# A change to a kernel

A Trainium2 kernel in Tile. Each change is traced through the code before it is run; then its result is given, and at the end why.

## The inputs

From the reference program:

~~~python
kernel_name = 'mk_metaformer_d2_conv_nchw256_4e482f'
~~~

The reference program's inputs, by name, type and shape:

~~~text
x: float32 [4, 256, 64, 64]
L0_conv_w_off: float32 [27, 256, 3, 3]
L0_conv_b_off: float32 [27]
L0_conv_w_conv: float32 [256, 256, 3, 3]
L0_ffn_U_i: float32 [256, 256]
L0_ffn_V_i: float32 [256, 256]
L0_ffn_b_i: float32 [256]
L0_ffn_U_f: float32 [256, 256]
L0_ffn_V_f: float32 [256, 256]
L0_ffn_b_f: float32 [256]
L0_ffn_U_c: float32 [256, 256]
L0_ffn_V_c: float32 [256, 256]
L0_ffn_b_c: float32 [256]
L0_ffn_U_o: float32 [256, 256]
L0_ffn_V_o: float32 [256, 256]
L0_ffn_b_o: float32 [256]
L1_conv_w: float32 [256, 3]
L1_conv_gamma: float32 [256]
L1_conv_beta: float32 [256]
L1_conv_running_mean: float32 [256]
L1_conv_running_var: float32 [256]
L1_ffn_U_i: float32 [256, 256]
L1_ffn_V_i: float32 [256, 256]
L1_ffn_b_i: float32 [256]
L1_ffn_U_f: float32 [256, 256]
L1_ffn_V_f: float32 [256, 256]
L1_ffn_b_f: float32 [256]
L1_ffn_U_c: float32 [256, 256]
L1_ffn_V_c: float32 [256, 256]
L1_ffn_b_c: float32 [256]
L1_ffn_U_o: float32 [256, 256]
L1_ffn_V_o: float32 [256, 256]
L1_ffn_b_o: float32 [256]
~~~

## The kernel

This version passes the check below. Parts that the changes do not touch are left out, as marked.

~~~python
from contextlib import ExitStack
import numpy as np
import concourse.bass as bass
import concourse.tile as tile
from concourse import bass_isa, mybir
from concourse._compat import with_exitstack
from concourse.bass import ds
from concourse.masks import make_identity
F32 = mybir.dt.float32
I32 = mybir.dt.int32
AF = mybir.ActivationFunctionType
ALU = mybir.AluOpType
AX = mybir.AxisListType
PSUM = bass.MemoryType.PSUM
DRAM = bass.MemoryType.DRAM
P = 128
B, C, H, W = 4, 256, 64, 64
T = H * W
NC = C // P
K = 9
NOM = 27
R = H // 2
NTILE = 2 * W
OC = 8
NB = 8
RING = 40
TX, TY = W + 3, H + 4
NENT = TX * TY
WARM = 16
FIRST = 2
TOL = 2e-6
def inv_sqrt(nc, pool, v, n):
    y = pool.tile([P, n], F32, name="nwy", tag=f"nwy{n}")
    t = pool.tile([P, n], F32, name="nwt", tag=f"nwt{n}")
    nc.vector.tensor_scalar(y.bitcast(I32), v.bitcast(I32), -0.5, float(0x5F3759DF), ALU.mult, ALU.add)
    for _ in range(3):
        nc.vector.tensor_mul(t, y, y)
        nc.vector.scalar_tensor_tensor(t, t, -0.5, v, ALU.mult, ALU.mult)
        nc.vector.scalar_tensor_tensor(y, t, 1.5, y, ALU.add, ALU.mult)
    return y
def row_stats(nc, pool, xs, eps, out=None):
    n = sum(x.shape[1] for x in xs)
    st = pool.tile([P, n, 6], F32, name="st", tag=f"st{n}")
    i = 0
    for x in xs:
        for j in range(x.shape[1]):
            nc.vector.bn_stats(st[:, i], x[:, j])
            i += 1
    return norm_of(nc, pool, st, eps, out)
def norm_of(nc, pool, st, eps, out=None):
    n = st.shape[1]
    s = pool.tile([P, n], F32, name="lns", tag=f"lns{n}")
    d = pool.tile([P, n], F32, name="lnd", tag=f"lnd{n}")
    v = pool.tile([P, n], F32, name="lnv", tag=f"lnv{n}")
    low = pool.tile([P, n], F32, name="low", tag=f"low{n}")
# ... lines 56 to 67 left out
def normalize(nc, out, x, rs, low, j, f=AF.Identity):
    nc.scalar.activation(out, x, f, scale=rs[:, j : j + 1], bias=low[:, j : j + 1])
def prepare(tc, pools, const, wts_, x_in, table):
    after = pools["after"]
# ... lines 72 to 79 left out
    gr = sm.tile([P, 2, OC, 2 * K], F32, name="gr", tag="gr", bufs=1)
    first = sm.tile([P, 1], F32, name="first", tag="first", bufs=1)
    def borders():
        zero = vp.tile([P, 2 * C], F32, name="zero", tag="vt", bufs=3)
        nc.vector.memset(zero, 0.0)
        for i in range(B):
            tab = tabs[i]
            nc.sync.dma_start(tab[0], zero[:TY])
            nc.sync.dma_start(tab[TX - 1], zero[:TY])
            nc.sync.dma_start(tab[1, :, 0:C], zero[:TY, 0:C])
            nc.sync.dma_start(tab[TX - 2, :, C:], zero[:TY, C:])
            for y in (0, 1, TY - 2, TY - 1):
                nc.sync.dma_start(tab[1 : TX - 1, y, :], zero[: TX - 2])
    plan = pools["dram"].tile([NTILE // OC, P, 5, OC, K], F32, name="plan")
    om = {}
    count = []
    def turned(even, odd):
        pt = ps_ms.tile([P, 2, NC, P], F32, name="pt", tag=("ms", "ys")[len(count) % 2])
        count.append(0)
        for e, x in enumerate((even, odd)):
            for k in range(NC):
                nc.tensor.transpose(pt[:, e, k], x[:, k * P : (k + 1) * P], ident)
        xt = cm_p.tile([P, 2, NC, P], F32, name="xc", tag="cm")
        nc.scalar.copy(xt, pt)
        return xt
    def taps(z, xt):
        zp = ps_ac.tile([P, 2, K * NOM], F32, name="zp", tag="acc")
        for e in range(2):
            for k in range(NC):
                nc.tensor.matmul(
# ... lines 110 to 113 left out
                    stop=(e + k == NC),
                    skip_group_check=True,
                )
        nc.scalar.copy(z, zp)
    def offsets(c0, z, lo, hi):
        n = z.shape[2]
        todo = []
        for e in range(2):
            for ky in range(3):
                es = (e + ky + 1) % 2
                pick = {(0, 0): from_above, (1, 2): from_below}.get((e, ky), ident)
                for kx in range(3):
                    a, b = max(c0 - kx + 1, lo), min(c0 + n - kx + 1, hi)
                    for o in range(a // OC, (b - 1) // OC + 1):
                        p, q = max(a, o * OC), min(b, o * OC + OC)
                        if p < q:
                            todo.append((o, e, p, q, pick, es, kx, ky))
        last = {t[0]: i for i, t in enumerate(todo)}
        done = [o for o in last if (o + 1) * OC < c0 + n or (o + 1) * OC == W == c0 + n]
        for i, (o, e, p, q, pick, es, kx, ky) in enumerate(todo):
            if o not in om:
                om[o] = ps_tr.tile([P, 2, OC, NOM], F32, name="om", tag="tr")
                nc.tensor.matmul(
                    om[o].rearrange("p e c o -> p (e c o)"),
                    ones,
                    brow.rearrange("p c o -> p (c o)"),
                    start=True,
                    stop=False,
                    skip_group_check=True,
                )
            j, tap = p + kx - 1 - c0, 3 * kx + ky
            nc.tensor.matmul(
# ... lines 146 to 148 left out
                start=False,
                stop=(o in done and last[o] == i),
                skip_group_check=True,
            )
        return done
    def samples(o, om):
        w = stp.tile([P, 2, 5, OC, K], F32, name="made", tag="made")
        idx = w[:, :, 4].bitcast(I32)
        pos = sm.tile([P, 2, OC, 2 * K], F32, name="pos", tag="pos", bufs=1)
# ... lines 158 to 161 left out
        m = sm.tile([P, 2, OC, K], F32, name="m", tag="m", bufs=1)
        nc.scalar.activation(m, om[:, :, :, 2 * K :], AF.Sigmoid)
        nc.vector.tensor_scalar(pos, pos, -2.0, float(H), ALU.max, ALU.min)
        whole = sm.tile([P, 2, OC, 2 * K], I32, name="whole", tag="whole", bufs=1)
        nc.vector.tensor_copy(whole, pos)
        fl = sm.tile([P, 2, OC, 2 * K], F32, name="fl", tag="fl", bufs=1)
# ... lines 168 to 172 left out
        nc.vector.tensor_scalar(
            over[:, :, :, 0::2], fl[:, :, :, 0::2], float(TY * 2 * C), first, ALU.mult, ALU.add
        )
        nc.vector.scalar_tensor_tensor(
# ... lines 177 to 179 left out
        m1 = sm.tile([P, 2, OC, K], F32, name="m1", tag="m1", bufs=1)
# ... lines 181 to 187 left out
    def keep(o, w):
        for e in range(2):
            nc.sync.dma_start(plan[e * (W // OC) + o], w[:, e])
    def to_table(t0, e, x):
        n = x.shape[1]
        for i in range(B):
            rows = tabs[i, :, 2 + e : 2 + H : 2].rearrange("x y c -> y x c")
            own = x[i * R : (i + 1) * R]
            both = bass.AP(own.tensor, own.offset, [own.ap[0], [C, n - 1], [1, 2 * C]])
            nc.sync.dma_start(rows[:, t0 + 2 : t0 + 1 + n], both)
            nc.sync.dma_start(rows[:, t0 + 1 + n : t0 + 2 + n, 0:C], own[:, n - 1 : n])
            nc.gpsimd.dma_start(rows[:, t0 + 1 : t0 + 2, C:], own[:, 0:1])
    split = W - WARM
    GC = 4
# ... lines 202 to 205 left out
    N = len(groups)
    tiles_of, norms = {}, {}
    def load(g, engine):
        if g < N:
            c, n = groups[g][2:]
            tiles_of[g] = [gp.tile([P, n, C], F32, name="xb", tag="square") for _ in range(2)]
            for e, x in enumerate(tiles_of[g]):
                engine.dma_start(x, x_in[:, e * W + c : e * W + c + n])
    def stats(g):
        if g < N:
            xs, n = tiles_of[g], groups[g][3]
            rs, low = row_stats(nc, sm, xs, 1e-6)
            norms[g] = [(x[:, j], rs, low, e * n + j) for j in range(n) for e, x in enumerate(xs)]
    def norm(g, n):
        for x, rs, low, j in norms[g][:n]:
            normalize(nc, x, x, rs, low, j)
        del norms[g][:n]
# ... lines 223 to 225 left out
    nc.sync.dma_start(gr, grid[0])
    nc.sync.dma_start(first, grid[1])
    borders()
    stats(0)
# ... lines 230 to 233 left out
    for g, (lo, hi, c, n) in enumerate(groups):
# ... lines 235 to 237 left out
        for j in range(n):
            nxt = tiles_of[g] if j + 1 < n else tiles_of.get(g + 1)
            if g + 1 < N:
                norm(g + 1, -(-2 * groups[g + 1][3] // n))
            now = xt
            if nxt is not None:
                xt = turned(*(x[:, (j + 1) % n] for x in nxt))
            taps(z[:, :, j], now)
            if j == 0 and summed is not None:
                ready += offsets(*summed)
        summed = (c, z, lo, hi)
        del tiles_of[g]
        if g + 1 < N and groups[g + 1][3] == GC:
            for e in range(2):
                to_table(groups[g + 1][2], e, tiles_of[g + 1][e])
# ... lines 253 to 262 left out
class InOrder:
    def __init__(self, tc):
        self.tc, self.last = tc, {}
    def __call__(self, ins):
        i = ins.ins
        if i.engine in self.last:
            self.tc.add_manual_dep(
                i,
                self.last[i.engine],
                mybir.DependencyInfo(mybir.DependencyClass.NoSync, mybir.DependencyReason.DATA),
                reason="in order",
            )
        self.last[i.engine] = i.name
class Ordered:
    class Engine:
        def __init__(self, engine, after):
            self.engine, self.after = engine, after
        def __getattr__(self, name):
            op = getattr(self.engine, name)
            def told(*args, **kw):
                ins = op(*args, **kw)
                self.after(ins)
                return ins
            return told
    def __init__(self, nc, after):
        self.nc = nc
        for e in ("tensor", "vector", "scalar", "gpsimd", "sync"):
            setattr(self, e, Ordered.Engine(getattr(nc, e), after))
    def __getattr__(self, name):
        return getattr(self.nc, name)
def lstm_weights(nc, pool, U, V, bias, tag="", late=lambda ins: None):
    Us = pool.tile([P, NC, 3, C], F32, name=f"Us{tag}")
    Vs = pool.tile([P, NC, 3, C], F32, name=f"Vs{tag}")
    bs = pool.tile([P, 3, NC], F32, name=f"bs{tag}")
    for g in range(3):
        late(nc.sync.dma_start(Us[:, :, g, :], U[g].rearrange("(k p) m -> p k m", p=P)))
        late(nc.sync.dma_start(Vs[:, :, g, :], V[g].rearrange("(k p) m -> p k m", p=P)))
        with nc.allow_non_contiguous_dma(reason="256 numbers"):
            late(nc.sync.dma_start(bs[:, g, :], bias[g].rearrange("(m p) -> p m", p=P)))
    return Us, Vs, bs
GATES = (2, 0, 1)
SHARED = ((2, 0), (1,))
def project(nc, G, Us, x, shared=SHARED):
    for gs in shared:
        for g in gs:
            for m in range(NC):
                for k in range(NC):
                    nc.tensor.matmul(
                        G[g][:, m],
                        Us[:, k, g, m * P : (m + 1) * P],
                        x[:, k],
                        start=(g == gs[0] and m == 0 and k == 0),
                        stop=False,
                        skip_group_check=True,
                    )
def project_two(nc, G, Us, x, half):
    todo = [(g, m, k) for g in GATES for m in range(NC) for k in range(NC)]
    for g, m, k in todo[half * len(todo) // 2 : (half + 1) * len(todo) // 2]:
        nc.tensor.matmul(
            G[g][:, m],
            Us[:, k, g, m * P : (m + 1) * P],
            x[:, :, k],
            start=(m == 0 and k == 0),
            stop=False,
            skip_group_check=True,
        )
def recur(nc, G, Vs, h, shared=SHARED):
    for gs in shared:
        for g in gs:
            for m in range(NC):
                for k in range(NC):
                    nc.tensor.matmul(
# ... lines 335 to 337 left out
                        start=False,
                        stop=(g == gs[-1] and m == NC - 1 and k == NC - 1),
                        skip_group_check=True,
                    )
def update(nc, pool, shape, G, bs, h, cell, out):
    tg = pool.tile(shape, F32, name="tg", tag="tg")
    ti = pool.tile(shape, F32, name="ti", tag="ti")
    to = pool.tile(shape, F32, name="to", tag="to")
    hc = pool.tile(shape, F32, name="hc", tag="hc")
    th = pool.tile(shape, F32, name="th", tag="th")
    nc.vector.tensor_mul(hc, h, cell)
    for t, g, f in ((tg, 2, AF.Tanh), (ti, 0, AF.Sigmoid)):
        for m in range(NC):
            nc.scalar.activation(t[:, m], G[g][:, m], f, bias=bs[:, g, m : m + 1])
    nc.vector.tensor_mul(tg, tg, ti)
    nc.vector.tensor_add(cell, hc, tg)
    for m in range(NC):
        nc.scalar.activation(to[:, m], G[1][:, m], AF.Sigmoid, bias=bs[:, 1, m : m + 1])
    nc.scalar.activation(th, cell, AF.Tanh)
    nc.vector.tensor_mul(out, to, th)
def segments(x):
    return x.rearrange("p k (i r) -> p k i r", i=B)
ORDER = [*range(NTILE - WARM, NTILE), *range(NTILE)]
def shift(nc, to, guess):
    to, guess = segments(to), segments(guess)
    nc.vector.memset(to[:, :, :, 0:1], 0.0)
    nc.vector.tensor_copy(to[:, :, :, 1:R], guess[:, :, :, 0 : R - 1])
class Spare:
    def __init__(self):
        self.todo = {}
    def give(self, engine, slot, us, do, room=lambda: True):
        self.todo.setdefault(engine, []).append((slot, us, do, room))
    def run(self, engine, slot, us, late=6):
        left = self.todo.get(engine, [])
        n = 0
        while n < len(left):
            ready, cost, do, room = left[n]
            if ready <= slot and room() and (cost <= us + 0.3 or slot - ready > late):
                del left[n]
                us -= cost
                do(slot)
            else:
                n += 1
    def empty(self):
        return not any(self.todo.values())
def sample_and_recur(tc, pools, const, wconv, x_in, table, plan, x1, x2, weights, cnt, gate):
    nc = Ordered(tc.nc, pools["after"])
# ... lines 385 to 392 left out
    give = spare.give
    PAIRS = NTILE * K // 2
    STEPS = len(ORDER)
    AHEAD = 5
    def place(n, k=1):
        return ring[:, n % RING : n % RING + k]
    chunk = {}
    def plan_of(c):
        if c not in chunk:
            chunk[c] = stp.tile([P, 5, OC, K], F32, name=f"used{c}", tag="used", bufs=3)
            nc.sync.dma_start(chunk[c], plan[c])
        return chunk[c]
    rounds = {}
    def gather(n):
        r = rounds[n] = {"units": [], "sq": [], "w": [], "v": []}
        for i in range(2):
# ... lines 409 to 413 left out
            sq = gp.tile([P, 4 * C], F32, name="square", tag="square")
# ... lines 415 to 419 left out
            )
            r["units"].append((q, kk))
            r["sq"].append(sq)
            r["w"].append([w[:, j, o, kk : kk + 1] for j in range(4)])
    def scale(n):
        r = rounds[n]
        for i in range(2):
            v = vp.tile([P, C], F32, name="v", tag="v", bufs=6)
            nc.scalar.activation(v, r["sq"][i][:, 0:C], AF.Copy, scale=r["w"][i][0])
            r["v"].append(v)
    def combine(n):
        r = rounds[n]
        for q in range(1, 4):
            for v, sq, w in zip(r["v"], r["sq"], r["w"]):
                nc.vector.scalar_tensor_tensor(v, sq[:, q * C : (q + 1) * C], w[q], v, ALU.mult, ALU.add)
    def turn(n):
        r = rounds[n]
        r["tr"] = ps_tr.tile([P, 2, NC, P], F32, name="tr", tag="tr")
        for i in range(2):
            for k in range(NC):
                nc.tensor.transpose(r["tr"][:, i, k], r["v"][i][:, k * P : (k + 1) * P], ident)
    def copy(n):
        r = rounds[n]
        r["vt"] = vp.tile([P, 2, NC, P], F32, name="vt", tag="vt", bufs=3)
        nc.scalar.copy(r["vt"], r["tr"])
    acc = {}
    def convolve(n, slot):
        r = rounds.pop(n)
        for i, (q, kk) in enumerate(r["units"]):
            p, j = divmod(q, 2)
            if (j, kk) == (0, 0):
                acc[p] = ps_ac.tile([P, 2, C], F32, name=f"acc{p}", tag="acc")
            for k in range(NC):
                nc.tensor.matmul(
# ... lines 454 to 456 left out
                    start=((j, kk, k) == (0, 0, 0)),
                    stop=(kk == K - 1 and k == NC - 1),
                    skip_group_check=True,
                )
            if (j, kk) == (1, K - 1):
                give("DVE", slot + 1, 0.0, lambda s, p=p: sampled(p, s))
    through = set(range(FIRST))
    def fetch(p):
        n = 2 * p
        if n < NTILE:
            assert n < RING or {n - RING, n - RING + 1} <= through
            nc.sync.dma_start(place(n, 2), x_in[:, ORDER[n] : ORDER[n] + 2])
        elif n % NB == 0:
            assert {*range(n - RING, n - RING + NB)} <= through
            nc.sync.dma_start(place(n, NB), x1[:, ORDER[n] : ORDER[n] + NB])
    sts = {}
    def stat(b):
        if b not in sts:
            sts[b] = [
                sm.tile([P, 2 * NB], F32, name=n, tag=f"{n}b", bufs=4) for n in ("su", "nm", "ss")
            ]
        return sts[b]
    def plus(x, a, b, j):
        su = stat(b)[0]
        nc.vector.scalar_tensor_tensor(x, x, 1.0, a, ALU.mult, ALU.add, accum_out=su[:, j : j + 1])
    def spread(n, k, b, j, slot):
        su, nm, ss = stat(b)
        nc.scalar.activation(nm[:, j : j + k], su[:, j : j + k], AF.Copy, scale=-1.0 / C)
        for i in range(k):
            c = slice(j + i, j + i + 1)
            sq = sm.tile([P, C], F32, name="sq", tag="sqb", bufs=1)
            nc.scalar.activation(sq, place(n + i)[:, 0], AF.Square, bias=nm[:, c], accum_out=ss[:, c])
        have[b] = have.get(b, 0) + k
        lo, hi = 0 if b < NTILE // NB else NB, 2 * NB if b >= 4 else NB
        parts = (lo, hi - 2, hi) if b == STEPS // NB + 1 else (lo, hi)
        for lo, hi in zip(parts, parts[1:]):
            if have[b] == hi - parts[0]:
                norms(b, lo, hi, slot + 1)
    have = {}
    def sampled(p, slot):
        x, a = place(2 * p, 2), acc.pop(p)
        b, j = divmod(2 * p, NB)
        for i in range(2):
            plus(x[:, i], a[:, i], b, j + i)
        nc.sync.dma_start(x1[:, ORDER[2 * p] : ORDER[2 * p] + 2], x)
        give("ACT", slot + 1, 1.5, lambda s: spread(2 * p, 2, b, j, s))
    eps = sm.tile([P, 2 * NB], F32, name="epsb", tag="epsb", bufs=1)
# ... lines 504 to 506 left out
    def norms(b, lo, hi, slot):
        _, nm, ss = stat(b)
        d, v, rs, low = (
            sm.tile([P, 2 * NB], F32, name=n, tag=f"{n}b{b}" if n in keep else f"{n}b", bufs=1 if n in keep else 3)[
                :, lo:hi
            ]
            for keep in (("rs", "low") if b < WARM // NB else (),)
            for n in ("d", "v", "rs", "low")
        )
        def newton():
            nc.vector.tensor_mul(d, rs, rs)
            nc.vector.scalar_tensor_tensor(d, d, -0.5, v, ALU.mult, ALU.mult)
            nc.vector.scalar_tensor_tensor(rs, d, 1.5, rs, ALU.add, ALU.mult)
        def first(slot):
            nc.vector.scalar_tensor_tensor(v, ss[:, lo:hi], 1.0 / C, eps[:, lo:hi], ALU.mult, ALU.add)
            nc.vector.tensor_scalar(
                rs.bitcast(I32), v.bitcast(I32), -0.5, float(0x5F3759DF), ALU.mult, ALU.add
            )
            newton()
            give("DVE", slot, 0.9, second)
        def second(slot):
            newton()
            newton()
            give("DVE", slot, 0.4, last)
        def last(slot):
            nc.vector.tensor_mul(low, nm[:, lo:hi], rs)
            if b < WARM // NB:
                normal[b] = rs, low
            if lo < NB:
                for p in range(FIRST // 2 if b == 0 else 0, NB // 2):
                    give("ACT", slot + 1 + 7 * p, 0.9, lambda s, p=p: normed(b, p, rs, low, s), room("xn", 2))
            if hi > NB:
                first = max(lo - NB, 0)
                at = slice(ORDER[(b - 2) * NB] + first, ORDER[(b - 2) * NB] + hi - NB)
                nc.vector.tensor_copy(gate.rs[:, at], rs[:, NB + first - lo :])
                nc.vector.tensor_copy(gate.low[:, at], low[:, NB + first - lo :])
                for p in range(first // 2, (hi - NB) // 2):
                    give(
                        "ACT",
                        slot + 2 + 3 * (p - first // 2),
# ... lines 547 to 549 left out
                    )
        give("DVE", slot, 0.9, first)
    taken = {"xn": 0, "y": 0, "ms": 0, "ys": 0, "cm": 0}
    def room(tag, n):
        return lambda: taken[tag] < n
    def normed(b, p, rs, low, slot):
        taken["xn"] += 1
        xn = yp.tile([P, 2, C], F32, name="xn", tag="xn")
        n = b * NB + 2 * p
        for i in range(2):
            normalize(nc, xn[:, i], place(n + i)[:, 0], rs, low, 2 * p + i)
        if n < WARM:
            through.update((n, n + 1))
        give("PE", slot + 1, 0.44, lambda s: turned(n, xn, s), room("ys", 1))
    def turned(n, xn, slot):
        taken["ys"] += 1
        pt = ps_ms.tile([P, 2, NC, P], F32, name="xt", tag="ys")
        for i in range(2):
            for k in range(NC):
                nc.tensor.transpose(pt[:, i, k], xn[:, i, k * P : (k + 1) * P], ident)
        taken["xn"] -= 1
        give("ACT", slot + 1, 0.6, lambda s: kept(n, pt), room("cm", 6))
    cms = {}
    def kept(n, pt):
        taken["cm"] += 1
        cms[n] = cm_p.tile([P, 2, NC, P], F32, name="cm", tag="cm")
        nc.scalar.copy(cms[n], pt)
        taken["ys"] -= 1
    def styled(b, p, slot):
        taken["y"] += 1
        n = b * NB + 2 * p
        y = yp.tile([P, 2, 2, C], F32, name="y", tag="y")
        def one(i):
            t = ORDER[n + i]
            for q, f in enumerate((AF.Identity, AF.Square)):
                normalize(nc, y[:, q, i], place(n + i)[:, 0], gate.rs, gate.low, t, f)
        def other(slot):
            one(1)
            through.update((n, n + 1))
            if n + 4 < STEPS:
                pending.append(y)
                give("DVE", slot + 1, 1.25, lambda s: lanes(y, s))
            else:
                give("PE", slot + 1, 1.88, lambda s: summed(y, n + 2 == STEPS, s))
                give("DVE", slot + 1, 0.75, lambda s: highest(y))
        one(0)
        give("ACT", slot, 1.15, other)
    def highest(y):
        nc.vector.tensor_max(gate.mx, gate.mx, y[:, 0])
        taken["y"] -= 1
    pending = []
    def lanes(y, slot):
        nc.vector.tensor_add(gate.lanes, gate.lanes, y)
        pending.pop()
        give("DVE", slot, 0.75, lambda s: highest(y))
    ys = []
    def summed(y, last, slot):
        assert not pending
        for x in (gate.lanes, y) if not ys else (y,):
            if not ys:
                ys.append(ps_ms.tile([B, 2, C], F32, name="ys", tag="ys"))
            for i in range(2):
                for q in range(2):
                    nc.tensor.matmul(
                        ys[0][:, q],
                        gate.own,
                        x[:, q, i],
                        start=(x is gate.lanes and i + q == 0),
                        stop=(last and i + q == 2),
                        skip_group_check=True,
                    )
        if last:
            give("DVE", slot + 1, 0.6, lambda s: nc.vector.tensor_copy(gate.sum, ys[0]))
    def step_slot(n):
        return START + (9 * n) // 2
    START = 52
    state = {}
    def begin():
        state["cell"] = st.tile(shape, F32, name="cell", tag="cell")
        state["cguess"] = st.tile(shape, F32, name="cguess", tag="cguess")
        state["hguess"] = st.tile(shape, F32, name="hguess", tag="hguess")
        state["h"] = st.tile(shape, F32, name="h", tag="h", bufs=3)
        state["hc"] = st.tile(shape, F32, name="hc", tag="hc")
        state["c"] = state["cguess"]
        for t in ("h", "cguess", "hc"):
            nc.vector.memset(state[t], 0.0)
    G = {}
    def project_part(n, gs):
        cm = cms[n - n % 2][:, n % 2]
        if gs == SHARED[0]:
            ga = ps_a.tile([P, 2, NC, P], F32, name="ga", tag="ga")
            G[n] = {gs[0]: ga[:, 0], gs[1]: ga[:, 1]}
        else:
            G[n][gs[0]] = ps_b.tile([P, NC, P], F32, name="gb", tag="gb")
        project(nc, G[n], Us, cm, (gs,))
        if gs == SHARED[1] and n % 2:
            del cms[n - 1]
            taken["cm"] -= 1
    def gates_of(n, gs):
        for g, f in gs:
            name = {2: "tg", 0: "ti", 1: "to"}[g]
            state[name] = st.tile(shape, F32, name=name, tag=name)
            for m in range(NC):
                nc.scalar.activation(state[name][:, m], G[n][g][:, m], f, bias=bs[:, g, m : m + 1])
    def added(n, slot):
        h = state.pop(("h", n))
        taken["ms"] += 1
        ht = ps_ms.tile([P, C], F32, name="ht", tag="ms")
        for k in range(NC):
            nc.tensor.transpose(ht[:, k * P : (k + 1) * P], h[:, k], ident)
        def add(slot):
            b, j = divmod(n, NB)
            plus(place(n)[:, 0], ht, b + 2, NB + j)
            taken["ms"] -= 1
            if j == NB - 1:
                t0 = ORDER[n] - NB + 1
                nc.sync.dma_start(x2[:, t0 : t0 + NB], place(b * NB, NB))
            give("ACT", slot + 1, 0.9, lambda s: spread(n, 1, b + 2, NB + j, s))
        give("DVE", slot + 1, 0.48, add)
    def core(s, engine):
        us = 0.0
        for n in sorted({max(0, (2 * (s - START - d)) // 9 + e) for d in range(5) for e in (0, 1)}):
            if not FIRST <= n < STEPS:
                continue
            at = s - step_slot(n)
            if engine == "PE":
                if n == FIRST and at in (-2, -1):
                    project_part(FIRST, SHARED[at + 2])
                    us += 1.8 if at == -2 else 0.9
                if at == 0 and n > FIRST:
                    recur(nc, G[n], Vs, state["h"], (SHARED[0],))
                    us += 1.8
                if at == 1 and n > FIRST:
                    recur(nc, G[n], Vs, state["h"], (SHARED[1],))
                    us += 0.9
                if at in (2, 3) and n + 1 < STEPS:
                    project_part(n + 1, SHARED[at - 2])
                    us += 1.8 if at == 2 else 0.9
                if at == 3 and n >= WARM:
                    give("PE", s, 0.22, lambda slot, n=n: added(n, slot), room("ms", 1))
            if engine == "ACT":
# ... lines 691 to 693 left out
                if at == 2:
                    gates_of(n, ((1, AF.Sigmoid),))
                    state["th"] = st.tile(shape, F32, name="th", tag="th")
                    nc.scalar.activation(state["th"], state["c"], AF.Tanh)
                    us += 0.9
            if engine == "DVE":
# ... lines 700 to 703 left out
                if at == 2:
                    h = state["hguess"] if n == WARM - 1 else st.tile(shape, F32, name="h", tag="h", bufs=3)
# ... lines 706 to 708 left out
                    if n == WARM - 1:
                        h = st.tile(shape, F32, name="h", tag="h", bufs=3)
# ... lines 711 to 714 left out
                    if n + 1 < STEPS:
                        state["hc"] = st.tile(shape, F32, name="hc", tag="hc")
# ... lines 717 to 719 left out
    BESIDE = {"ACT": 1.7, "DVE": 1.1, "PE": 1.9}
    ALONE = {"ACT": (0.3, -1, 1.6, 1.2, 0.3), "DVE": (0.5, -1, 1.3, 1.0, 0.5), "PE": (-1, 0.3, 0.3, 2.0, 0.3)}
    def fill(engine, s, us):
        if s < PAIRS + 4:
            spare.run(engine, s, BESIDE[engine] - us)
        elif s < PAIRS + 16 or s > step_slot(STEPS - 1) + 3:
            spare.run(engine, s, 9.0)
        else:
            n = (2 * (s - START)) // 9
            spare.run(engine, s, ALONE[engine][s - step_slot(n if step_slot(n) <= s else n - 1)], 1000)
    begin()
    for p in range(2):
# ... lines 732 to 735 left out
    s = 0
    while s <= step_slot(STEPS) or not spare.empty():
        if s % 9 == 0 and s // 9 + 2 <= STEPS // 2 - 1:
            p = s // 9 + 2
            fetch(p)
            if p >= NTILE // 2:
# ... lines 742 to 748 left out
                )
        if 0 <= s - 2 < PAIRS:
            copy(s - 2)
        us = core(s, "ACT")
        if s + 1 < PAIRS:
            scale(s + 1)
        fill("ACT", s, us)
        if s < PAIRS:
            combine(s)
        fill("DVE", s, core(s, "DVE"))
        if 0 <= s - 3 < PAIRS:
            convolve(s - 3, s)
        fill("PE", s, core(s, "PE"))
        if 0 <= s - 1 < PAIRS:
            turn(s - 1)
        if s + AHEAD < PAIRS:
            gather(s + AHEAD)
        s += 1
    return lambda: count_held(nc, st, cnt, ((state["cell"], state["cguess"]), (state["h"], state["hguess"])))
def count_held(nc, st, cnt, pairs):
    for i, (end, guess) in enumerate(pairs):
        d = st.tile([P, NC, P], F32, name="dif", tag="hc")
        nc.vector.tensor_sub(d, end, guess)
        nc.vector.tensor_mul(d, d, d)
        ok = st.tile([P, NC, P], F32, name="ok", tag="th")
# ... lines 774 to 782 left out
def gated_lstm(tc, pools, const, weights, src, dst, cnt, gate):
# ... lines 784 to 790 left out
    N, NBATCH = len(ORDER), len(ORDER) // NB
    def load(b):
        if b < NBATCH:
            t0 = ORDER[b * NB]
            nc.sync.dma_start(ring[:, b % 3], src[:, t0 : t0 + NB])
    def store(b, lo=0, hi=NB):
        t0 = ORDER[b * NB]
        nc.sync.dma_start(dst[:, t0 + lo : t0 + hi], ring[:, b % 3, lo:hi])
    sts, normal, turned, cms = {}, {}, {}, {}
    def gated(b, j):
        if b >= NBATCH:
            return
        t, x = ORDER[b * NB] + j, ring[:, b % 3, j]
        lo, hi = part(b, j)
        if j == lo:
            sts[b, lo] = sm.tile([P, hi - lo, 6], F32, name="st", tag=f"st{hi - lo}")
        d = yp.tile([P, C], F32, name="d", tag="y")
        normalize(nc, d, x, rs_y, low_y, t)
        nc.vector.tensor_mul(d, d, gb)
        nc.vector.tensor_add(x, x, d)
        nc.vector.bn_stats(sts[b, lo][:, j - lo], x)
    def part(b, j):
        if b > 0:
            return 0, NB
        return (FIRST, FIRST + 2) if j < FIRST + 2 else (FIRST + 2, NB)
    def norms(b, lo=0):
        if b < NBATCH:
            normal[b, lo] = norm_of(nc, sm, sts.pop((b, lo)), 1e-5)
    def norm(b, p):
        if b < NBATCH:
            xn = yp.tile([P, 2, C], F32, name="xn", tag="xn")
            for i in range(2):
                j = 2 * p + i
                lo, _ = part(b, j)
                normalize(nc, xn[:, i], ring[:, b % 3, j], *normal[b, lo], j - lo)
            turned[b, p] = xn
    def turn(b, p):
        if b < NBATCH:
            xn = turned.pop((b, p))
            pt = ps_ms.tile([P, 2, NC, P], F32, name="xt", tag="ys")
            for i in range(2):
                for k in range(NC):
                    nc.tensor.transpose(pt[:, i, k], xn[:, i, k * P : (k + 1) * P], ident)
            turned[b, p] = pt
    def keep(b, p):
        if b < NBATCH:
            cms[b, p] = cm_p.tile([P, 2, NC, P], F32, name="cm", tag="cm")
            nc.scalar.copy(cms[b, p], turned.pop((b, p)))
    banks = {}
    def project_half(n, half):
# ... lines 841 to 843 left out
        if half == 0:
            one = ("ga", "gb")[n // 2 % 2]
            banks[n] = {
                g: pools[at].tile([P, NC, 2, P], F32, name=f"g{at}", tag=at)
# ... lines 848 to 852 left out
    def gates_at(n):
        return {g: bank[:, :, n % 2] for g, bank in banks[n - n % 2].items()}
    cell = st.tile(shape, F32, name="cell", tag="cell")
    cguess = st.tile(shape, F32, name="cguess", tag="cguess")
    hguess = st.tile(shape, F32, name="hguess", tag="hguess")
    hc = st.tile(shape, F32, name="hc", tag="hc")
# ... lines 859 to 862 left out
    def ready(b, p):
        norm(b, p)
        turn(b, p)
        keep(b, p)
    c, last = cguess, None
    for j in range(FIRST, FIRST + 2):
        gated(0, j)
# ... lines 870 to 876 left out
    def put(b, j, out):
        ht = ps_ms.tile([P, C], F32, name="ht", tag="ms")
        for k in range(NC):
            nc.tensor.transpose(ht[:, k * P : (k + 1) * P], out[:, k], ident)
        nc.vector.tensor_add(ring[:, b % 3, j], ring[:, b % 3, j], ht)
# ... lines 882 to 907 left out
    for n in range(FIRST, N):
        b, j = divmod(n, NB)
        G = gates_at(n)
        if n > FIRST:
            recur(nc, G, Vs, h, [(g,) for g in GATES])
        tg, ti, to, th = (st.tile(shape, F32, name=t, tag=t) for t in ("tg", "ti", "to", "th"))
        out = hguess if n == WARM - 1 else st.tile(shape, F32, name="h", tag="h", bufs=3)
# ... lines 915 to 922 left out
        if n == WARM - 1:
            h = st.tile(shape, F32, name="h", tag="h", bufs=3)
# ... lines 925 to 927 left out
        if n + 1 < N:
            hc = st.tile(shape, F32, name="hc", tag="hc")
# ... lines 930 to 933 left out
        project_half(n - n % 2 + 2, n % 2)
        if last is not None:
            put(*last)
            if last[:2] == (NBATCH - 1, NB // 2 - 1):
                store(last[0], 0, NB // 2)
            if last[1] == NB - 1:
                store(last[0])
                load(last[0] + 3)
        if j == NB - 1 and b < 2:
            load(b + 3)
        last = (b, j, out) if n >= WARM else None
        spare(b, j)
    put(*last)
    store(last[0], NB // 2, NB)
    count_held(nc, st, cnt, ((cell, cguess), (h, hguess)))
class Gate:
    def __init__(self, tc, pools, const, params):
# ... lines 951 to 953 left out
        self.low = kp.tile([P, NTILE], F32, name="glow", tag="glow")
        self.rs = kp.tile([P, NTILE], F32, name="grs", tag="grs")
        self.mx = kp.tile([P, 2, C], F32, name="gmx", tag="gmx")
        nc.vector.memset(self.mx, -3.0e38)
        self.lanes = kp.tile([P, 2, 2, C], F32, name="lanes", tag="lanes")
        nc.vector.memset(self.lanes, 0.0)
        self.sum = self.lanes[:B, :, 0]
        self.own = kp.tile([P, B], F32, name="own", tag="own")
        ident = const[0]
        nc.vector.tensor_reduce(self.own, ident.rearrange("p (i r) -> p i r", i=B), AX.X, ALU.add)
    def gates(self, meanwhile):
# ... lines 965 to 968 left out
        NU = NC * 3
        BIG = 3.0e38
        def each(v, n):
            return v.unsqueeze(1).to_broadcast([P, B, n])
        u = wk.tile([P, B, NC, 3], F32, name="u", tag="u")
        mx = wk.tile([P, C], F32, name="mx", tag="mx")
        nc.vector.tensor_max(mx, self.mx[:, 0], self.mx[:, 1])
        pm = ps_ms.tile([P, NC, P], F32, name="pm", tag="ms")
# ... lines 977 to 981 left out
        pq = ps_ms.tile([P, 2, NC, B], F32, name="pq", tag="ys")
# ... lines 983 to 987 left out
        va = wk.tile([P, B * NC], F32, name="va", tag="va")
# ... lines 989 to 995 left out
        ud = self.pools["dram"].tile([B, P * NU], F32, name="ud", tag="ud")
        nc.sync.dma_start(ud.rearrange("i (p s) -> p i s", s=NU), uf)
        ubs = []
        for i in range(B):
            ubs.append(gp.tile([P, P * NU], F32, name="ub", tag="square"))
            nc.sync.dma_start(ubs[i], ud[i : i + 1].to_broadcast([P, P * NU]))
        OWN = 4
        minus = wk.tile([P, B, NU - OWN], F32, name="minus", tag="minus")
        nc.scalar.activation(minus, uf[:, :, OWN:], AF.Copy, scale=-1.0)
        meanwhile()
        le = wk.tile([P, B, NU], F32, name="le", tag="le")
        net = wk.tile([P, B, NU - OWN], F32, name="net", tag="net")
        both = wk.tile([P, B, NU - OWN], F32, name="both", tag="both")
        cmp = gp.tile([P, P * NU], F32, name="cmp", tag="square")
        for i, ub in enumerate(ubs):
# ... lines 1011 to 1014 left out
            for j in range(NU - OWN):
                sg = gp.tile([P, P * NU], F32, name="sg", tag="square")
# ... lines 1017 to 1021 left out
        pick = wk.tile([P, 2, B], F32, name="pick", tag="pick")
        here = wk.tile([P, 2, B, NU], F32, name="here", tag="here")
# ... lines 1024 to 1029 left out
        mid = wk.tile([P, 2, B], F32, name="mid", tag="mid")
# ... lines 1031 to 1033 left out
        med = wk.tile([P, B], F32, name="med", tag="med")
        nc.vector.tensor_add(med, mid[:, 0], mid[:, 1])
        e = wk.tile([P, B, NU], F32, name="e", tag="e")
        e3 = wk.tile([P, B, NU], F32, name="e3", tag="e3")
# ... lines 1038 to 1043 left out
        z = wk.tile([P, B, NC], F32, name="z", tag="z")
# ... lines 1045 to 1048 left out
        gt = wk.tile([P, B, NC], F32, name="gt", tag="gt")
        nc.scalar.activation(gt, z, AF.Sigmoid)
        G2 = wk.tile([P, NC, P], F32, name="G2", tag="G2")
        pg = ps_ms.tile([P, C], F32, name="gp", tag="ms")
# ... lines 1053 to 1057 left out
        gb = self.pools["keep"].tile([P, C], F32, name="gb", tag="gb")
        nc.vector.tensor_copy(gb, pg)
        return self.rs, self.low, gb
def rstd(nc, out, var, eps):
    nc.scalar.activation(out, var, AF.Sqrt, bias=eps)
    nc.vector.reciprocal(out, out)
def channel_mean(nc, out, mean_w, x):
    for k in range(NC):
        nc.tensor.matmul(out, mean_w, x[:, k], start=(k == 0), stop=(k == NC - 1))
def over_chunks(ap):
    a = ap.unsqueeze(1)
    return a.to_broadcast([a.shape[0], NC, *a.shape[2:]])
def project_all(nc, G, Us, x):
    for g in GATES:
        for m in range(NC):
            for k in range(NC):
                nc.tensor.matmul(
                    G[g][:, m],
                    Us[:, k, g, m * P : (m + 1) * P],
                    x[:, k],
                    start=(m == 0 and k == 0),
                    stop=False,
                    skip_group_check=True,
                )
def recur_all(nc, G, Vs, h):
    for g in GATES:
        for m in range(NC):
            for k in range(NC):
                nc.tensor.matmul(
                    G[g][:, m],
                    Vs[:, k, g, m * P : (m + 1) * P],
                    h[:, k],
                    start=False,
                    stop=(m == NC - 1 and k == NC - 1),
                    skip_group_check=True,
                )
def lstm_in_order(tc, X, const, U, V, bias):
# ... lines 1095 to 1097 left out
    with ExitStack() as ctx:
        wp = ctx.enter_context(tc.tile_pool(name="ow", bufs=1))
        wk = ctx.enter_context(tc.tile_pool(name="ok", bufs=2))
        st = ctx.enter_context(tc.tile_pool(name="os", bufs=3))
        ps_g = ctx.enter_context(tc.tile_pool(name="op_g", bufs=1, space=PSUM))
        ps_s = ctx.enter_context(tc.tile_pool(name="op_s", bufs=2, space=PSUM))
        Us, Vs, bs = lstm_weights(nc, wp, U, V, bias)
        hist = wp.tile([P, NC, B, W + 1], F32, name="hist")
        cell = wp.tile(shape, F32, name="ocell")
# ... lines 1107 to 1109 left out
        with tc.For_i(0, H, 1) as i:
            d = wk.tile([P, NC, B, W], F32, name="d", tag="d")
            for k in range(NC):
                nc.vector.tensor_copy(d[:, k].unsqueeze(3), X5[:, k, :, :, ds(i, 1)])
            mean = ps_s.tile([P, B, W], F32, name="mean", tag="st")
            channel_mean(nc, mean, mean_w, d)
            nc.vector.tensor_sub(d, d, over_chunks(mean))
            sq = wk.tile([P, NC, B, W], F32, name="sq", tag="sq")
            nc.scalar.activation(sq, d, AF.Square)
            var = ps_s.tile([P, B, W], F32, name="var", tag="st")
            channel_mean(nc, var, mean_w, sq)
            r = wk.tile([P, B, W], F32, name="r", tag="r")
            rstd(nc, r, var, eps5)
            nc.vector.tensor_mul(d, d, over_chunks(r))
            G = [ps_g.tile([P, NC, B, W], F32, name=f"oG{g}") for g in range(3)]
# ... lines 1125 to 1132 left out
def channel_gate(tc, X, const, w, gamma, beta, mean, var):
    nc = tc.nc
    _, mean_w, eps6, eps5 = const
    NB = 512
    NU = NC * 3
    BIG = 3.0e38
    with ExitStack() as ctx:
        wp = ctx.enter_context(tc.tile_pool(name="gw", bufs=1))
        dram = ctx.enter_context(tc.tile_pool(name="gd", bufs=2, space=DRAM))
        yp = ctx.enter_context(tc.tile_pool(name="gy", bufs=1))
        wk = ctx.enter_context(tc.tile_pool(name="gk", bufs=2))
        ps = ctx.enter_context(tc.tile_pool(name="gp", bufs=4, space=PSUM))
        ws = wp.tile([P, NC, 3], F32, name="ws")
        nc.sync.dma_start(ws, w.rearrange("(k p) u -> p k u", p=P))
        vec = {}
        for name, a in (("gamma", gamma), ("beta", beta), ("rmean", mean), ("rvar", var)):
            vec[name] = wp.tile([P, NC], F32, name=name)
            with nc.allow_non_contiguous_dma(reason="256 numbers"):
                nc.sync.dma_start(vec[name], a.rearrange("(k p) -> p k", p=P))
        scale = wp.tile([P, NC], F32, name="scale")
        rstd(nc, scale, vec["rvar"], eps5)
        nc.vector.tensor_mul(scale, scale, vec["gamma"])
        for b in range(B):
            y = yp.tile([P, NC, T], F32, name="y", tag="y")
            bn = wk.tile([P, NC, T // NB, 6], F32, name="bn", tag="bn")
            for j in range(T // NB):
                cols = slice(j * NB, (j + 1) * NB)
                yj = y[:, :, cols]
                mu = ps.tile([P, NB], F32, name="mu", tag="st")
                channel_mean(nc, mu, mean_w, X[:, :, b, cols])
                nc.vector.tensor_sub(yj, X[:, :, b, cols], over_chunks(mu))
                sq = wk.tile([P, NC, NB], F32, name="sq", tag="sq")
                nc.scalar.activation(sq, yj, AF.Square)
                vr = ps.tile([P, NB], F32, name="vr", tag="st")
                channel_mean(nc, vr, mean_w, sq)
                r = wk.tile([P, NB], F32, name="r", tag="r")
# ... lines 1169 to 1172 left out
            u = wk.tile([P, NC, 3], F32, name="u", tag="u")
            for k in range(NC):
                mv = wk.tile([P, 2], F32, name="mv", tag="mv")
# ... lines 1176 to 1179 left out
            ud = dram.tile([P, NU], F32, name="ud", tag="ud")
            uf = u.rearrange("p k s -> p (k s)")
            nc.sync.dma_start(ud, uf)
            ub = wk.tile([P, P * NU], F32, name="ub", tag="ub")
            nc.sync.dma_start(ub, ud.rearrange("(a p) s -> a (p s)", a=1).to_broadcast([P, P * NU]))
            lt = wk.tile([P, NU], F32, name="lt", tag="lt")
            le = wk.tile([P, NU], F32, name="le", tag="le")
            cmp = wk.tile([P, P * NU], F32, name="cmp", tag="cmp")
# ... lines 1188 to 1190 left out
            pick = wk.tile([P, 2], F32, name="pick", tag="pick")
            for i, place in enumerate((P * NU // 2 - 1, P * NU // 2)):
                here = wk.tile([P, NU], F32, name="here", tag="here")
                cand = wk.tile([P, NU], F32, name="cand", tag="cand")
# ... lines 1195 to 1200 left out
            mid = wk.tile([P, 2], F32, name="mid", tag="mid")
            nc.gpsimd.partition_all_reduce(mid, pick, P, bass_isa.ReduceOp.max)
            med = wk.tile([P, 1], F32, name="med", tag="med")
            nc.vector.tensor_scalar(med, mid[:, 0:1], mid[:, 1:2], 0.5, ALU.add, ALU.mult)
            e = wk.tile([P, NC, 3], F32, name="e", tag="e")
            e3 = wk.tile([P, NC, 3], F32, name="e3", tag="e3")
# ... lines 1207 to 1210 left out
            z = wk.tile([P, NC], F32, name="z", tag="z")
# ... lines 1212 to 1215 left out
            gate = wk.tile([P, NC], F32, name="gate", tag="gate")
# ... lines 1217 to 1220 left out
def in_order(tc, x1, out, ffn, gate):
    nc = tc.nc
    with ExitStack() as ctx:
        cp = ctx.enter_context(tc.tile_pool(name="oc", bufs=1))
        X = cp.tile([P, NC, B, T], F32, name="X")
        ident = cp.tile([P, P], F32, name="oident")
        make_identity(nc, ident)
        mean_w = cp.tile([P, P], F32, name="mean_w")
        nc.gpsimd.memset(mean_w, 1.0 / C)
        eps6 = cp.tile([P, 1], F32, name="eps6")
        nc.gpsimd.memset(eps6, 1e-6)
        eps5 = cp.tile([P, 1], F32, name="eps5")
        nc.gpsimd.memset(eps5, 1e-5)
        const = (ident, mean_w, eps6, eps5)
        def each_tile():
            for t in range(NTILE):
                e, x = divmod(t, W)
                yield t, [X[:, :, im, x * H + e : (x + 1) * H : 2] for im in range(B)]
        with ExitStack() as ctx2:
            tp = ctx2.enter_context(tc.tile_pool(name="oin", bufs=2))
            ps = ctx2.enter_context(tc.tile_pool(name="oin_p", bufs=2, space=PSUM))
            for t, cols in each_tile():
                a = tp.tile([P, C], F32, name="a", tag="a")
                nc.sync.dma_start(a, x1[:, t])
                pt = ps.tile([P, NC, P], F32, name="opt", tag="opt")
# ... lines 1246 to 1252 left out
        with ExitStack() as ctx2:
            tp = ctx2.enter_context(tc.tile_pool(name="oout", bufs=2))
            ps = ctx2.enter_context(tc.tile_pool(name="oout_p", bufs=2, space=PSUM))
            for t, cols in each_tile():
                c = tp.tile([P, NC, P], F32, name="c", tag="c")
                for u in range(B):
                    nc.vector.tensor_copy(c[:, :, u * R : (u + 1) * R], cols[u])
                pt = ps.tile([P, C], F32, name="opt", tag="opt")
                for k in range(NC):
                    nc.tensor.transpose(pt[:, k * P : (k + 1) * P], c[:, k], ident)
                a = tp.tile([P, C], F32, name="a", tag="a")
# ... lines 1264 to 1266 left out
def metaformer_kernel(ctx: ExitStack, tc: tile.TileContext, a: dict, out: bass.AP):
    nc = tc.nc
    fp = ctx.enter_context(tc.tile_pool(name="flag", bufs=1))
    dr = ctx.enter_context(tc.tile_pool(name="dram", bufs=1, space=DRAM))
    cnt = fp.tile([P, 2, 2], F32, name="cnt")
    x1 = dr.tile([P, NTILE, C], F32, name="x1d")
    x2 = dr.tile([P, NTILE, C], F32, name="x2d")
    ffn = [[[a[f"L{layer}_ffn_{kind}_{g}"] for g in "ioc"] for kind in "UVb"] for layer in range(2)]
    gate = [a[f"L1_conv_{n}"] for n in ("w", "gamma", "beta", "running_mean", "running_var")]
    with ExitStack() as main:
        def pool(name, bufs, space=None):
            kw = {} if space is None else {"space": space}
            return main.enter_context(tc.tile_pool(name=name, bufs=bufs, **kw))
# ... lines 1280 to 1297 left out
        ident = cp.tile([P, P], F32, name="ident")
        make_identity(nc, ident)
        from_above = cp.tile([P, P], F32, name="from_above")
        nc.vector.tensor_copy(from_above[:, 1:], ident[:, : P - 1])
        nc.vector.memset(from_above.rearrange("p (i r) -> p i r", i=B)[:, :, 0:1], 0.0)
        from_below = cp.tile([P, P], F32, name="from_below")
# ... lines 1304 to 1306 left out
        pools["ring"] = cp.tile([P, RING, C], F32, name="ring")
        pools["numbers"] = lambda table: table.rearrange("e (c a) -> (e c) a", a=1)
        pools["after"] = InOrder(tc)
        woff = cp.tile([P, NC, K * NOM], F32, name="woff")
        nc.sync.dma_start(woff, a["w_off"].rearrange("(n p) k o -> p n (k o)", p=P))
        ones = cp.tile([1, P], F32, name="ones")
        nc.vector.memset(ones, 1.0)
        brow = cp.tile([1, 2 * OC, NOM], F32, name="brow")
# ... lines 1315 to 1317 left out
        wconv = cp.tile([P, NC, K, C], F32, name="wconv")
        table = dr.tile([B * NENT, 2 * C], F32, name="table")
# ... lines 1320 to 1322 left out
        ws = cp.tile([P, NC, 3], F32, name="ws")
        nc.sync.dma_start(ws, gate[0].rearrange("(k p) u -> p k u", p=P))
        vec = []
        for name, v in zip(("gamma", "beta", "rmean", "rvar"), gate[1:]):
            t = cp.tile([P, NC], F32, name=name)
# ... lines 1328 to 1332 left out
        scale = cp.tile([P, NC], F32, name="scale")
        nc.vector.tensor_mul(scale, gamma, inv_sqrt(nc, pools["small"], rvar, NC))
        gt = Gate(tc, pools, const, (ws, scale, rmean, beta))
        held = sample_and_recur(
            tc, pools, const, wconv, a["x"], table, plan, x1, x2, weights[0], cnt[:, 0], gt
        )
        gated_lstm(tc, pools, const, weights[1], x2, out, cnt[:, 1], gt.gates(held))
    held = fp.tile([P, 1], F32, name="held")
    nc.vector.tensor_reduce(held, cnt.rearrange("p l i -> p (l i)"), AX.X, ALU.add)
    bad = fp.tile([P, 1], F32, name="bad")
    all_held = 4.0 * NC * B * (R - 1)
    nc.vector.tensor_scalar(bad, held, all_held - 0.5, None, ALU.is_lt)
    anybad = fp.tile([P, 1], F32, name="anybad")
    nc.gpsimd.partition_all_reduce(anybad, bad, P, bass_isa.ReduceOp.max)
    flag = fp.tile([P, 1], I32, name="flag")
# ... lines 1348 to 1351 left out
def sampling_grid():
    grid = np.empty((B, R, 2, OC, K, 2), np.float32)
    tap = np.arange(K)
    grid[..., 0] = np.arange(OC)[:, None] - 1 + tap // 3
    grid[..., 1] = (2 * np.arange(R)[:, None] + np.arange(2))[:, :, None, None] - 1 + tap % 3
    first = (np.repeat(np.arange(B), R)[:, None] * NENT + 2 * TY + 2) * 2 * C
    return grid.reshape(P, 2, OC, 2 * K), first.astype(np.float32)
def tiles_of(x):
    return np.ascontiguousarray(x.reshape(B, W, R, 2, C).transpose(0, 2, 3, 1, 4)).reshape(P, NTILE, C)
def from_tiles(r):
    return r.reshape(B, R, 2, W, C).transpose(0, 3, 1, 2, 4).reshape(B, W, H, C)
def kernel(**inputs):
# ... lines 1364 to 1378 left out
    aps = {
        n: nc.dram_tensor(f"in_{n}_dram", v.shape, mybir.dt.from_np(v.dtype), kind="ExternalInput").ap()
        for n, v in host.items()
    }
    out = nc.dram_tensor("out_0_dram", (P, NTILE, C), F32, kind="ExternalOutput").ap()
# ... lines 1384 to 1388 left out
~~~

## The check

Each version is built for the chip and then run in the instruction-level simulator with its race detector on. The run must end, and the outputs must be finite and agree with the reference within bounds. A version can fail by a data race, a semaphore race, a deadlock, NaN or inf, wrong values, a read of memory that it has not written, or a refusal by the build. The simulator fills memory that was never written with NaN and refuses most reads of bytes that still belong to an earlier tile. Tile gives a tile its slot at its first write; tiles of one tag take their slots in the order in which the code first writes them, while other ready work may be reordered; a deadlock over slots is found when the kernel is built.

## Change 1, to the kernel above

~~~diff
--- before.py
+++ after.py
@@ -586,7 +586,7 @@
         def other(slot):
             one(1)
             through.update((n, n + 1))
-            if n + 4 < STEPS:
+            if slot < PAIRS - 8:
                 pending.append(y)
                 give("DVE", slot + 1, 1.25, lambda s: lanes(y, s))
             else:
~~~

### Trace

1. The diff has one hunk. In `styled.other`, `if n + 4 < STEPS:` becomes `if slot < PAIRS - 8:`. The condition picks between `lanes` (DVE adds `y` into `gate.lanes`) and `summed` (PE matmuls into `ys[0]`, a PSUM tile of pool `ps_ms`, tag `"ys"`). Also touched are `pending` and the life of `y` (tag `"y"`). No shape, operand or semaphore line is altered.

2. Constants: `PAIRS = 128*9//2 = 576`, so the threshold is slot 568. `STEPS = 144` and `step_slot(n) = 52 + 9n//2`. Before, only n = 140 and n = 142 reached `summed`. Step 143 is at slot 52+643 = 695, so both came near the end.

3. First trips: batch 2 (n = 16..23) ends at step 23, slot 155. Its styled pairs run far below 568 and take `lanes`, as before.

4. Crossing: batch 13 (n = 104..111) ends at step 111, slot 551. `added` is given at 554, `add` at 555 and `spread` at 556, then `norms`. Styled pairs start near 561 and are spaced by `3 * (p - first // 2)`, reaching about 570. Batch 14 ends at step 119, slot 587, so all of it lies beyond 568. Thus `ys.append(ps_ms.tile([B, 2, C], ..., tag="ys"))` now happens near slot 570, or by batch 14 just after 590.

5. End of life of `ys[0]`: its last reader is `nc.vector.tensor_copy(gate.sum, ys[0])`, given only when `last` is true, meaning `n + 2 == STEPS`, n = 142. That needs `added` for step 143, after slot 695. The tile holds its slot for over 100 slots.

6. Does anything else need tag `"ys"` meanwhile? `turned` in `sample_and_recur` does: `pt = ps_ms.tile([P, 2, NC, P], F32, name="xt", tag="ys")`. Batch 15 (n = 120..127) is sampled only around slots 543 to 579, its norms follow, and `normed` is spaced by `7 * p`, so its turns run to roughly 605. For steps 128..143, `fetch(p)` runs at `s = 9*(p-2)`; p = 71 gives 621, and the pair must be present in `ring` before it is normalized. Transposes into `"ys"` therefore follow the allocation of `ys[0]`. The old condition put it at n = 140, after step 139 at slot 677, when these turns were due to be over.

7. How many slots has `"ys"`? The pool line is omitted. Evidence: `room("ys", 1)` counts one live tile, and `prepare` alternates `("ms", "ys")[len(count) % 2]` to get two buffers. By bank size, `xt` is 2*2*128*4 = 2048 B, a full bank. The Trainium skill's PSUM page gives 8 banks per partition. `offsets` with c0 = 4, n = 4 touches o = 0 and o = 1 while o = 0 is not done (8 < 8 is false), so `"tr"` needs 2. `ga`, `gb` and `ms` need one each. With two for `"acc"`, as overlap suggests, exactly one is left for `"ys"`. The `"acc"` count is inferred, so a second `"ys"` slot is not excluded outright.

8. With one slot: the transpose that first writes `xt` waits for the release of `ys[0]`. That release needs the n = 142 `summed` matmuls and the DVE copy. Those matmuls follow the transpose in PE order, which `InOrder` pins by `add_manual_dep`. They also depend through data: `kept` copies `xt` to `cms[n]`, `project_part` reads it, the recurrence makes `h`, `added` adds it into `ring`, and that feeds `styled`. The cycle closes.

9. Does the counter prevent this? `taken["ys"]` is raised only in `turned`. `summed` never raises it and its `give` has no room test, so `room("ys", 1)` still admits the transpose.

10. Could `assert not pending` fire first? A `lanes` left at the crossing costs 1.25 against at most 1.1+0.3, so it fits an empty DVE slot or is forced after six. `summed` costs 1.88 on a PE whose core work takes 0.9 or 1.8 in most slots, so it tends to run later. The omitted DVE costs prevent an exact answer; firing looks unlikely.

11. Values: `start` is set only on the first lanes matmul, and the first matmul to the second half finds cleared bits and overwrites. Each `y` is added once, by `lanes` or by `summed`, so the sum would be right if it ran.

12. Early `highest` can lower `taken["y"]` while a delayed `summed` still has to read that `y`, so a new `y` on ACT may wait for a later PE instruction. That is a second possible wait, secondary to step 8.

13. Ranking: the held `"ys"` slot comes first and does not depend on timing if the tag has one buffer. The forecast is a slot deadlock found at the build; the residual doubt is the omitted buffer count.

Verdict before the run: it deadlocks (chance of passing: 8 in 100).

### Result

The version deadlocked.

~~~text
DeadlockException: Deadlock detected!
Tile xt_27039 (needed by I-27040, InstMatmult from kernel.py::283) is waiting for a slot of tag 'ys' of pool 'misc' (bufs=1); all of that tag's slots are held by ys_26969.
If the tiles on a line above must be live at the same time, raise bufs= for their tag or give some of them another tag.
  line 1384, in kernel: with tile.TileContext(nc, schedule_with_timeline_sim=True) as tc:
~~~

## Trying a fix

Steps 5 to 8 found it: ys_26969 holds the one 'ys' slot of pool 'misc' (bufs=1) that transpose I-27040 needs for xt_27039. The repair moves the long-lived sum to tag "tr"; step 12's early release of y is mended too.

~~~diff
--- before.py
+++ after.py
@@ -592,5 +592,4 @@
             else:
                 give("PE", slot + 1, 1.88, lambda s: summed(y, n + 2 == STEPS, s))
-                give("DVE", slot + 1, 0.75, lambda s: highest(y))
         one(0)
         give("ACT", slot, 1.15, other)
@@ -608,5 +607,5 @@
         for x in (gate.lanes, y) if not ys else (y,):
             if not ys:
-                ys.append(ps_ms.tile([B, 2, C], F32, name="ys", tag="ys"))
+                ys.append(ps_tr.tile([B, 2, C], F32, name="ys", tag="tr"))
             for i in range(2):
                 for q in range(2):
@@ -619,4 +618,5 @@
                         skip_group_check=True,
                     )
+        give("DVE", slot + 1, 0.75, lambda s: highest(y))
         if last:
             give("DVE", slot + 1, 0.6, lambda s: nc.vector.tensor_copy(gate.sum, ys[0]))
~~~

The turned transposes keep "ys" to themselves. Tag "tr" likely has two slots; each copy precedes the next turn in code order, so one slot suffices while the sum holds the other. Its 2048 bytes fit one bank. highest now follows summed, so y is not offered again before its matmuls are emitted. The risks are the unprinted count of "tr" and shifted styled work on ACT delaying a normed pair; both look modest. Chance of passing: 83 in 100.

The patched version passed the check.

The patched version, not run on a chip, passed, so moving the sum to "tr" with `highest` behind `summed` cures the fault. The change stays: late pairs go to `summed`. A "tr" slot is held until the sum is copied, and `highest` is now emitted only after `summed`. That move of `highest` was not tested alone, so the run does not prove it necessary. The count of "tr" was inferred, since its pool line is left out, and stays unconfirmed. "acc" is another possible place, untried.

## Why change 1 failed

The rule that decides, from the message and the code: a slot stays held until its tile's last use, and a new tile of the tag waits while every slot of the tag is held. Before the change, `if n + 4 < STEPS:` let only n = 140 and 142 reach `summed`. By then every `xt` of `sample_and_recur` had been written, because `project_part(142, ...)`, which reads the copy of the last `xt`, is called from slot 688 on, and `added` for step 141, which the styling of n = 140 needs, is given only at slot 689.

On a chip. The build stops while the instructions are being ordered, so no program exists and nothing reaches a chip.

The trace in hindsight. The verdict was right; steps 5 to 9 decided it.

Step 4 is false in "Styled pairs start near 561": `norms(15)` needs 16 entries in `have`, and p = 63 is convolved last at slot 9*63+11 = 578, so batch 13 is styled after about 580. By then the last `turn`, at slot 576, is past.

Step 6 gives too early a bound in "after step 139 at slot 677": the part of `norms(19)` that styles n = 140 needs six entries, steps 136 to 141, and `step_slot(141)` is 686. Neither point changes the cycle.

Step 7 inferred the buffer count of "ys", and the message confirms it. Step 10's assert did not fire, since the error arose in scheduling. Step 12's second wait appeared in no message; the patched version emits `highest` after `summed`, so whether that wait would have closed a cycle remains untested.

To carry over. When a change makes a tile start earlier or end later, list every other tile of its tag that the code first writes between its first write and its last use, and check the tag's `bufs` and whether any room counter counts the longer-lived tile.
